# Weight block loads moved from the SP queue to the GpSimd queue in a matmul kernel with split bf16 weights

A Trainium2 kernel in raw Bass, reviewed for correctness before it was run.

## The reference

~~~python
import numpy as np
import jax
import jax.numpy as jnp
def _softmax(x, axis=-1):
    return jax.nn.softmax(x, axis=axis)
def _gelu(x):
    return jax.nn.gelu(x, approximate=True)
def _silu(x):
    return jax.nn.silu(x)
def _sigmoid(x):
    return jax.nn.sigmoid(x)
def _layernorm(x, axis=-1, eps=1e-05):
    m = jnp.mean(x, axis=axis, keepdims=True)
    v = jnp.var(x, axis=axis, keepdims=True)
    return (x - m) / jnp.sqrt(v + eps)
def _scatter_add(tgt, idx, src, axis=0):
    return tgt.at[idx].add(src)
def _segment_sum(src, seg, n):
    return jax.ops.segment_sum(src, seg, n)
kernel_name = 'mk_rec_standalone_d1_rec_r8_a2f685'
def setup_inputs(seed: int=0):
    np.random.seed(seed)
    _w = jnp.asarray
    def _rec_inputs():
        import jax
        import jax.numpy as jnp
        _rk = jax.random.key(seed)
        r_entity_idxs = jax.random.bernoulli(jax.random.fold_in(_rk, 1), 0.5, (1024, 12500)).astype(jnp.float32)
        return r_entity_idxs
    r_entity_idxs = _rec_inputs()
    def _L0_rec_setup():
        import jax, jax.numpy as jnp
        import numpy as np
        BATCH = 256
        N_ENTITIES = 12500
        LATENT = 128
        key = jax.random.key(seed)
        k1, k2 = jax.random.split(key)
        entity_idxs = jax.random.randint(k1, (BATCH, N_ENTITIES), 0, 2).astype(jnp.float32)
        W = jax.random.normal(k2, (LATENT, N_ENTITIES), dtype=jnp.float32) * (1.0 / np.sqrt(N_ENTITIES))
        return {'entity_idxs': entity_idxs, 'W': W}
    _L0_rec_all = _L0_rec_setup()
    _L0_rec_in = {k: v for k, v in _L0_rec_all.items() if k in ('W',)}
    del _L0_rec_all
    return {'r_entity_idxs': r_entity_idxs, 'L0_rec_W': _L0_rec_in['W']}
def reference(r_entity_idxs, L0_rec_W):
    import jax
    import jax.numpy as jnp
    def _L0_rec_ref(entity_idxs, W):
        import jax, jax.numpy as jnp
        import numpy as np
        BATCH = 256
        N_ENTITIES = 12500
        LATENT = 128
        entities = jnp.einsum('be,le->bl', entity_idxs, W)
        s = jnp.sum(entity_idxs, axis=1)
        s_safe = jnp.where(s != 0, s, 1.0)
        scale = jnp.where(s != 0, 1.0 / s_safe, 1.0)
        return entities * scale[:, None]
    y = _L0_rec_ref(r_entity_idxs, L0_rec_W)
    return y
_drawn_inputs = setup_inputs
def setup_inputs(seed=0):
    import zlib
    import numpy as np
    out = dict(_drawn_inputs(seed))
    spreads = {}
    factors = {}
    for name, (base, spread) in spreads.items():
        noise = np.random.default_rng([zlib.crc32(name.encode()), seed]).standard_normal(out[name].shape)
        drawn = base * np.exp(spread * noise) if base else spread * noise
        out[name] = jnp.asarray(drawn.astype(out[name].dtype))
    for name, factor in factors.items():
        out[name] = (out[name] * factor).astype(out[name].dtype)
    return out
~~~

## The kernel before

This version passed the check below.

~~~python
from contextlib import ExitStack
import concourse.bass as bass
from concourse import mybir
F32 = mybir.dt.float32
BF16 = mybir.dt.bfloat16
U16 = mybir.dt.uint16
I32 = mybir.dt.int32
ALU = mybir.AluOpType
ACT = mybir.ActivationFunctionType
AX = mybir.AxisListType
P = 128
T = 8
CHUNK = 2
CHUNKS = T // CHUNK
SLOTS = 2
LOW, TOP = 0, 1
PARTS = 3
PIECE = 2
def rec_kernel(nc, x_t, w_t, out):
    E, B = x_t.shape
    L = w_t.shape[1]
    BANKS = B // P
    PIECES = BANKS // PIECE
    USERS = PIECE * P
    BLOCKS = E // (P * T)
    head_rows = E - BLOCKS * P * T
    head = [(r, min(P, head_rows - r)) for r in range(0, head_rows, P)]
    HEAD = len(head)
    ONES = PARTS * L
    N = ONES + 1
    LOADS = [(q, 0, T) for q in range(PIECES - 2)]
    LOADS += [(PIECES - 2, j, j + T // 2) for j in range(0, T, T // 2)]
    LOADS += [(PIECES - 1, j, j + CHUNK) for j in range(0, T, CHUNK)]
    LAST_COL = BLOCKS * CHUNKS
    CHECKS = LAST_COL + 2 * len(LOADS)
    assert BLOCKS % 2 == 0 and BLOCKS >= 4 and HEAD == 2 and N < 512 and B % USERS == 0
    x_blocks = x_t[head_rows:E, :].rearrange("(n p j) b -> n p j b", p=P, j=T)
    w_blocks = w_t[head_rows:E, :].rearrange("(n p j) l -> n p j l", p=P, j=T)
    with ExitStack() as ctx:
        def sb(name, shape, dt):
            return ctx.enter_context(nc.sbuf_tensor(name, shape, dt))
        def sem(name):
            return ctx.enter_context(nc.semaphore(name))
        x_sb = sb("x_sb", [P, SLOTS, T, B], F32)
        w_raw = sb("w_raw", [P, SLOTS, T, L], F32)
        w_rest = sb("w_rest", [P, T, L], F32)
        w_parts = sb("w_parts", [P, SLOTS, T, N], BF16)
        low_max = sb("low_max", [P, CHECKS], F32)
        act_out = sb("act_out", [P, 2, CHUNK * B], BF16)
        any_low = sb("any_low", [P, 1], BF16)
        one = sb("one", [P, 1], BF16)
        inexact = sb("inexact", [1, 1], I32)
        row_sum = sb("row_sum", [P, BANKS, 3], F32)
        y_sum = sb("y_sum", [P, BANKS, L], F32)
        y = sb("y", [P, BANKS, L], F32)
        w_full = sb("w_full", [P, SLOTS, T, L + 1], F32)
        acc = ctx.enter_context(nc.psum_tensor("acc", [P, BANKS, 512], F32))
        x_top = x_sb[:, :, :, :].bitcast(BF16).rearrange("p s j (b h) -> p s j b h", h=2)[:, :, :, :, TOP]
        x_low = x_sb[:, :, :, :].bitcast(U16).rearrange("p s j (b h) -> p s j b h", h=2)[:, :, :, :, LOW]
        w_top = w_raw[:, :, :, :].bitcast(BF16).rearrange("p s j (l h) -> p s j l h", h=2)[:, :, :, :, TOP]
        rest_top = w_rest[:, :, :].bitcast(BF16).rearrange("p j (l h) -> p j l h", h=2)[:, :, :, TOP]
        def part(s, k, rows=P, tiles=slice(0, T)):
            return w_parts[0:rows, s, tiles, k * L:(k + 1) * L]
        WHOLE = [(P, slice(0, T))]
        SHORT = [(rows, slice(k, k + 1)) for k, (_, rows) in enumerate(head)]
        def chunk(c):
            return slice(c * CHUNK, (c + 1) * CHUNK)
        def users(q):
            return slice(q * USERS, (q + 1) * USERS)
        def bank(b):
            return slice(b * P, (b + 1) * P)
        x_in = [[sem(f"x_in_{s}_{c}") for c in range(CHUNKS)] for s in range(SLOTS)]
        w_in = [sem(f"w_in_{s}") for s in range(SLOTS)]
        x_head_in = [sem(f"x_head_in_{k}") for k in range(HEAD)]
        w_head_in = sem("w_head_in")
        last_in = [sem(f"last_in_{k}") for k in range(len(LOADS))]
        ones_set = sem("ones_set")
        hi_done = sem("hi_done")
        rest_done = sem("rest_done")
        mid_done = sem("mid_done")
        split_done = sem("split_done")
        products_done = sem("products_done")
        dve_checked = sem("dve_checked")
        act_checked = sem("act_checked")
        bank_full = sem("bank_full")
        lo_out = sem("lo_out")
        mid_added = sem("mid_added")
        sum_step = sem("sum_step")
        inverse_done = sem("inverse_done")
        y_summed = sem("y_summed")
        y_ready = sem("y_ready")
        y_out = sem("y_out")
        low_known = sem("low_known")
        low_summed = sem("low_summed")
        path_known = sem("path_known")
        full_in = [sem(f"full_in_{s}") for s in range(SLOTS)]
        full_used = sem("full_used")
        full_bank = sem("full_bank")
        full_step = sem("full_step")
        full_ready = sem("full_ready")
        full_out = sem("full_out")
        block = ctx.enter_context(nc.Block())
        @block.gpsimd
        def _(pool):
            nc.gpsimd.memset(w_parts[:, :, :, ONES:N], 1.0)
            nc.gpsimd.memset(w_full[:, :, :, L:L + 1], 1.0)
            nc.gpsimd.memset(one[:, :], 1.0)
            nc.gpsimd.memset(low_max[:, :], 0.0).then_inc(ones_set, 1)
        @block.sync
        def _(sp):
            def load_w(m, s):
                sp.dma_start(w_raw[:, s, :, :].rearrange("p j l -> p (j l)"),
                             w_blocks[m - 1].rearrange("p j l -> p (j l)")).then_inc(w_in[s], 16)
            def load_x(m, s, c):
                sp.dma_start(x_sb[:, s, chunk(c), :].rearrange("p j b -> p (j b)"),
                             x_blocks[m - 1, :, chunk(c), :].rearrange("p j b -> p (j b)")).then_inc(x_in[s][c], 16)
            def free_chunk(m, c):
                sp.wait_ge(products_done, m * CHUNKS + c + 1)
                sp.wait_ge(act_checked if c % 2 else dve_checked, m * CHUNKS + c + 1)
            def load_x_head(k):
                row, rows = head[k]
                sp.dma_start(x_sb[0:rows, 0, k, :], x_t[row:row + rows, :]).then_inc(x_head_in[k], 16)
            load_x_head(0)
            for k, (row, rows) in enumerate(head):
                sp.dma_start(w_raw[0:rows, 0, k, :], w_t[row:row + rows, :]).then_inc(w_head_in, 16)
            load_x_head(1)
            load_w(1, 1)
            load_x(1, 1, 0)
            load_x(1, 1, 1)
            sp.wait_ge(split_done, 1)
            load_w(2, 0)
            load_x(1, 1, 2)
            load_x(1, 1, 3)
            with sp.Fori(1, BLOCKS // 2) as i:
                for s in range(SLOTS):
                    m = 2 * i + s
                    sp.wait_ge(split_done, m)
                    load_w(m + 1, 1 - s)
                    for c in range(CHUNKS):
                        free_chunk(m - SLOTS, c)
                        load_x(m, s, c)
            for c in range(CHUNKS):
                free_chunk(BLOCKS - SLOTS, c)
            for k, (q, j, end) in enumerate(LOADS):
                sp.dma_start(x_sb[:, 0, j:end, users(q)],
                             x_blocks[BLOCKS - 1, :, j:end, users(q)]).then_inc(last_in[k], 16)
            for q in range(PIECES):
                sp.wait_ge(y_ready, (q + 1) * PIECE)
                sp.dma_start(out[users(q), :].rearrange("(b p) l -> p b l", p=P),
                             y[:, q * PIECE:(q + 1) * PIECE, :]).then_inc(y_out, 16)
            sp.wait_ge(path_known, 1)
            with sp.If(sp.value_load(inexact[0:1, 0:1], min_val=0, max_val=1) != 0):
                def load_full(n, s):
                    sp.dma_start(w_full[:, s, :, 0:L], w_blocks[n]).then_inc(full_in[s], 16)
                    sp.dma_start(x_sb[:, s, :, :], x_blocks[n]).then_inc(full_in[s], 16)
                load_full(0, 0)
                load_full(1, 1)
                with sp.Fori(1, BLOCKS // 2) as i:
                    for s in range(SLOTS):
                        sp.wait_ge(full_used, 2 * i + s - 1)
                        load_full(2 * i + s, s)
                sp.wait_ge(full_used, BLOCKS - 1)
                for k, (row, rows) in enumerate(head):
                    sp.dma_start(w_full[0:rows, 0, k, 0:L], w_t[row:row + rows, :]).then_inc(full_in[0], 16)
                    sp.dma_start(x_sb[0:rows, 0, k, :], x_t[row:row + rows, :]).then_inc(full_in[0], 16)
                sp.wait_ge(y_out, 16 * PIECES)
                sp.wait_ge(full_ready, BANKS)
                sp.dma_start(out.rearrange("(b p) l -> p b l", p=P), y[:, :, :]).then_inc(full_out, 16)
                sp.wait_ge(full_out, 16)
            sp.wait_ge(y_out, 16 * PIECES)
        @block.scalar
        def _(act):
            def hi(s, shape=WHOLE):
                for rows, tiles in shape:
                    op = nc.scalar.activation(part(s, 0, rows, tiles), w_top[0:rows, s, tiles, :], ACT.Copy)
                op.then_inc(hi_done, 1)
            def mid(m, s, shape=WHOLE):
                act.wait_ge(rest_done, m + 1)
                for rows, tiles in shape:
                    op = nc.scalar.activation(part(s, 1, rows, tiles), rest_top[0:rows, tiles, :], ACT.Copy)
                op.then_inc(mid_done, 1)
            def low_sum(low, rows, buf, col, count):
                tiles, n = low.shape[1:]
                nc.scalar.activation(act_out[0:rows, buf, 0:tiles * n].rearrange("p (j b) -> p j b", j=tiles), low,
                                     ACT.Copy, accum_out=low_max[0:rows, bass.ds(col, 1)]).then_inc(act_checked, count)
            def check(m, s, c, landed):
                act.wait_ge(act_checked, m * CHUNKS + c - 3)
                act.wait_ge(x_in[s][c], landed)
                low_sum(x_low[:, s, chunk(c), :], P, c // 2, m * CHUNKS + c, 2)
            def step(m, s, x_landed, w_landed):
                act.wait_ge(w_in[1 - s], w_landed)
                act.wait_ge(products_done, m * CHUNKS)
                hi(1 - s)
                check(m, s, 1, x_landed)
                mid(m + 1, 1 - s)
                check(m, s, 3, x_landed)
            act.wait_ge(w_head_in, 16 * HEAD)
            hi(0, SHORT)
            mid(0, 0, SHORT)
            act.wait_ge(ones_set, 1)
            act.wait_ge(x_head_in[1], 16)
            low_sum(x_low[0:head[1][1], 0, 1:2, :], head[1][1], 0, 1, CHUNKS)
            act.wait_ge(w_in[1], 16)
            hi(1)
            mid(1, 1)
            with act.Fori(0, BLOCKS // 2 - 1) as i:
                step(2 * i + 1, 1, 16 * (i + 1), 16 * (i + 1))
                step(2 * i + 2, 0, 16 * (i + 1), 16 * (i + 2))
            step(BLOCKS - 1, 1, 16 * (BLOCKS // 2), 16 * (BLOCKS // 2))
            def lo_to_sbuf(b):
                act.wait_ge(bank_full, b + 1)
                nc.scalar.activation(y_sum[:, b, :], acc[:, b, 2 * L:3 * L], ACT.Copy).then_inc(lo_out, 1)
            def scale(b):
                act.wait_ge(y_summed, b + 1)
                act.wait_ge(inverse_done, b // PIECE + 1)
                nc.scalar.activation(y[:, b, :], y_sum[:, b, :], ACT.Copy,
                                     scale=row_sum[:, b, 2:3]).then_inc(y_ready, 1)
            def check_last(k):
                q, j, end = LOADS[k]
                act.wait_ge(act_checked, LAST_COL - 1 + k if k else LAST_COL - 2)
                act.wait_ge(last_in[k], 16)
                low_sum(x_low[:, 0, j:end, bank(q * PIECE + 1)], P, k % 2, LAST_COL + 2 * k + 1, 1)
            for k, (q, j, end) in enumerate(LOADS):
                if k < len(LOADS) - 1:
                    check_last(k)
                if j == 0 and q:
                    scale((q - 1) * PIECE)
                if end == T:
                    for b in range(q * PIECE, (q + 1) * PIECE):
                        lo_to_sbuf(b)
            scale(BANKS - PIECE)
            check_last(len(LOADS) - 1)
        @block.vector
        def _(dve):
            def rest(m, s, shape=WHOLE):
                dve.wait_ge(hi_done, m + 1)
                for rows, tiles in shape:
                    op = nc.vector.tensor_tensor(w_rest[0:rows, tiles, :], w_raw[0:rows, s, tiles, :],
                                                 part(s, 0, rows, tiles), ALU.subtract)
                op.then_inc(rest_done, 1)
            def lo(m, s, shape=WHOLE):
                dve.wait_ge(mid_done, m + 1)
                for rows, tiles in shape:
                    op = nc.vector.tensor_tensor(part(s, 2, rows, tiles), w_rest[0:rows, tiles, :],
                                                 part(s, 1, rows, tiles), ALU.subtract)
                op.then_inc(split_done, 1)
            def low_largest(low, rows, col, count):
                nc.vector.tensor_reduce(low_max[0:rows, bass.ds(col, 1)], low, AX.XY, ALU.max).then_inc(
                    dve_checked, count)
            def check(m, s, c, landed):
                dve.wait_ge(x_in[s][c], landed)
                low_largest(x_low[:, s, chunk(c), :], P, m * CHUNKS + c, 2)
            def step(m, s, x_landed):
                dve.wait_ge(split_done, m + 1)
                rest(m + 1, 1 - s)
                check(m, s, 0, x_landed)
                lo(m + 1, 1 - s)
                check(m, s, 2, x_landed)
            rest(0, 0, SHORT)
            lo(0, 0, SHORT)
            dve.wait_ge(ones_set, 1)
            dve.wait_ge(x_head_in[0], 16)
            low_largest(x_low[0:head[0][1], 0, 0:1, :], head[0][1], 0, CHUNKS)
            dve.wait_ge(split_done, 1)
            rest(1, 1)
            lo(1, 1)
            with dve.Fori(0, BLOCKS // 2 - 1) as i:
                step(2 * i + 1, 1, 16 * (i + 1))
                step(2 * i + 2, 0, 16 * (i + 1))
            step(BLOCKS - 1, 1, 16 * (BLOCKS // 2))
            def row_sum_is_zero(q, col):
                banks = slice(q * PIECE, (q + 1) * PIECE)
                return nc.vector.tensor_scalar(row_sum[:, banks, 0], acc[:, banks, col], 0.0, None, ALU.is_equal)
            def safe_row_sum(q, col):
                banks = slice(q * PIECE, (q + 1) * PIECE)
                return nc.vector.tensor_tensor(row_sum[:, banks, 1], acc[:, banks, col], row_sum[:, banks, 0], ALU.add)
            def inverse_row_sum(q):
                banks = slice(q * PIECE, (q + 1) * PIECE)
                return nc.vector.reciprocal(row_sum[:, banks, 2], row_sum[:, banks, 1])
            def add_part(b, k):
                return nc.vector.tensor_tensor(y_sum[:, b, :], acc[:, b, k * L:(k + 1) * L], y_sum[:, b, :], ALU.add)
            def finish(q):
                b, c = q * PIECE, q * PIECE + 1
                dve.wait_ge(lo_out, b + 1)
                add_part(b, 1).then_inc(mid_added, 1)
                dve.wait_ge(lo_out, c + 1)
                row_sum_is_zero(q, ONES).then_inc(sum_step, 1)
                add_part(c, 1).then_inc(mid_added, 1)
                dve.wait_ge(sum_step, 2 * q + 1)
                safe_row_sum(q, ONES).then_inc(sum_step, 1)
                dve.wait_ge(mid_added, b + 1)
                add_part(b, 0).then_inc(y_summed, 1)
                dve.wait_ge(sum_step, 2 * q + 2)
                inverse_row_sum(q).then_inc(inverse_done, 1)
                dve.wait_ge(mid_added, c + 1)
                add_part(c, 0).then_inc(y_summed, 1)
                dve.wait_ge(inverse_done, q + 1)
                dve.wait_ge(y_summed, c + 1)
                nc.vector.tensor_scalar(y[:, c, :], y_sum[:, c, :], row_sum[:, c, 2:3], None,
                                        ALU.mult).then_inc(y_ready, 1)
            def check_last(k):
                q, j, end = LOADS[k]
                dve.wait_ge(last_in[k], 16)
                low_largest(x_low[:, 0, j:end, bank(q * PIECE)], P, LAST_COL + 2 * k, 1)
            for k, (q, j, end) in enumerate(LOADS):
                if k < len(LOADS) - 1:
                    check_last(k)
                if end == T:
                    finish(q)
            check_last(len(LOADS) - 1)
            dve.wait_ge(act_checked, LAST_COL + len(LOADS))
            dve.wait_ge(dve_checked, LAST_COL + len(LOADS))
            nc.vector.tensor_reduce(any_low[:, :], low_max[:, :], AX.X, ALU.max).then_inc(low_known, 1)
            dve.wait_ge(low_summed, 1)
            nc.vector.tensor_scalar(inexact[0:1, 0:1], acc[0:1, 0, N:N + 1], 0.0, None,
                                    ALU.is_gt).then_inc(path_known, 1)
            dve.wait_ge(path_known, 1)
            with dve.If(dve.value_load(inexact[0:1, 0:1], min_val=0, max_val=1) != 0):
                dve.wait_ge(y_out, 16 * PIECES)
                for q in range(PIECES):
                    dve.wait_ge(full_bank, (q + 1) * PIECE)
                    row_sum_is_zero(q, L).then_inc(full_step, 1)
                    dve.wait_ge(full_step, 3 * q + 1)
                    safe_row_sum(q, L).then_inc(full_step, 1)
                    dve.wait_ge(full_step, 3 * q + 2)
                    inverse_row_sum(q).then_inc(full_step, 1)
                    dve.wait_ge(full_step, 3 * q + 3)
                    for b in range(q * PIECE, (q + 1) * PIECE):
                        nc.vector.tensor_scalar(y[:, b, :], acc[:, b, 0:L], row_sum[:, b, 2:3], None,
                                                ALU.mult).then_inc(full_ready, 1)
        @block.tensor
        def _(pe):
            def product(s, j, rows, b, first=False, last=False):
                return nc.tensor.matmul(acc[:, b, 0:N], x_top[0:rows, s, j, b * P:(b + 1) * P],
                                        w_parts[0:rows, s, j, :], start=first, stop=last)
            def step(m, s, x_landed):
                pe.wait_ge(split_done, m + 1)
                for c in range(CHUNKS):
                    pe.wait_ge(x_in[s][c], x_landed)
                    for j in range(c * CHUNK, (c + 1) * CHUNK):
                        for b in range(BANKS):
                            mm = product(s, j, P, b)
                    mm.then_inc(products_done, 1)
            pe.wait_ge(ones_set, 1)
            pe.wait_ge(split_done, 1)
            for k, (row, rows) in enumerate(head):
                pe.wait_ge(x_head_in[k], 16)
                for b in range(BANKS):
                    mm = product(0, k, rows, b, first=k == 0)
            mm.then_inc(products_done, CHUNKS)
            with pe.Fori(0, BLOCKS // 2 - 1) as i:
                step(2 * i + 1, 1, 16 * (i + 1))
                step(2 * i + 2, 0, 16 * (i + 1))
            step(BLOCKS - 1, 1, 16 * (BLOCKS // 2))
            pe.wait_ge(split_done, BLOCKS + 1)
            for k, (q, first, end) in enumerate(LOADS):
                pe.wait_ge(last_in[k], 16)
                for b in range(q * PIECE, (q + 1) * PIECE):
                    for j in range(first, end):
                        mm = product(0, j, P, b, last=j == T - 1)
                    if end == T:
                        mm.then_inc(bank_full, 1)
            pe.wait_ge(low_known, 1)
            nc.tensor.matmul(acc[0:1, 0, N:N + 1], any_low[:, :], one[:, :], start=True,
                             stop=True).then_inc(low_summed, 1)
            pe.wait_ge(path_known, 1)
            with pe.If(pe.value_load(inexact[0:1, 0:1], min_val=0, max_val=1) != 0):
                def product_full(s, j, rows, b, first, last):
                    return nc.tensor.matmul(acc[:, b, 0:L + 1], x_sb[0:rows, s, j, b * P:(b + 1) * P],
                                            w_full[0:rows, s, j, :], start=first, stop=last)
                def multiply_full(s, landed, first):
                    pe.wait_ge(full_in[s], landed)
                    for j in range(T):
                        for b in range(BANKS):
                            mm = product_full(s, j, P, b, first and j == 0, False)
                    mm.then_inc(full_used, 1)
                multiply_full(0, 32, True)
                multiply_full(1, 32, False)
                with pe.Fori(1, BLOCKS // 2) as i:
                    for s in range(SLOTS):
                        multiply_full(s, 32 * i + 32, False)
                pe.wait_ge(full_in[0], 32 * (BLOCKS // 2) + 32 * HEAD)
                for b in range(BANKS):
                    for k, (row, rows) in enumerate(head):
                        mm = product_full(0, k, rows, b, False, k == HEAD - 1)
                    mm.then_inc(full_bank, 1)
def kernel(r_entity_idxs, L0_rec_W):
    import numpy as np
    import concourse.bacc as bacc
    from concourse.bass_utils import run_bass_kernel_spmd
    nc = bacc.Bacc("TRN2", target_bir_lowering=False, num_devices=1)
    arrays = {"x_t": np.ascontiguousarray(np.asarray(r_entity_idxs).T),
              "w_t": np.ascontiguousarray(np.asarray(L0_rec_W).T)}
    x_t = nc.dram_tensor("x_t", arrays["x_t"].shape, F32, kind="ExternalInput").ap()
    w_t = nc.dram_tensor("w_t", arrays["w_t"].shape, F32, kind="ExternalInput").ap()
    out = nc.dram_tensor("out", (x_t.shape[1], w_t.shape[1]), F32, kind="ExternalOutput").ap()
    rec_kernel(nc, x_t, w_t, out)
    result = run_bass_kernel_spmd(nc, [arrays], core_ids=[0])
    return result.results[0]["out"]
~~~

## The change

The change takes the streaming loads of `w_raw` off the SP queue and issues them from GpSimd, after its start-up memsets and in its own `Fori`, behind the same `split_done` waits. SP then streams only the activations. An x chunk can be fetched as soon as `free_chunk` says its slot is free, without waiting for the weight split of the preceding block. Block order, slot parity and semaphore counts are kept.

~~~diff
--- before.py
+++ after.py
@@ -105,13 +105,21 @@
             nc.gpsimd.memset(w_parts[:, :, :, ONES:N], 1.0)
             nc.gpsimd.memset(w_full[:, :, :, L:L + 1], 1.0)
             nc.gpsimd.memset(one[:, :], 1.0)
             nc.gpsimd.memset(low_max[:, :], 0.0).then_inc(ones_set, 1)
+            def load_w(m, s):
+                pool.dma_start(w_raw[:, s, :, :].rearrange("p j l -> p (j l)"),
+                               w_blocks[m - 1].rearrange("p j l -> p (j l)")).then_inc(w_in[s], 16)
+            load_w(1, 1)
+            pool.wait_ge(split_done, 1)
+            load_w(2, 0)
+            with pool.Fori(1, BLOCKS // 2) as i:
+                for s in range(SLOTS):
+                    m = 2 * i + s
+                    pool.wait_ge(split_done, m)
+                    load_w(m + 1, 1 - s)
         @block.sync
         def _(sp):
-            def load_w(m, s):
-                sp.dma_start(w_raw[:, s, :, :].rearrange("p j l -> p (j l)"),
-                             w_blocks[m - 1].rearrange("p j l -> p (j l)")).then_inc(w_in[s], 16)
             def load_x(m, s, c):
                 sp.dma_start(x_sb[:, s, chunk(c), :].rearrange("p j b -> p (j b)"),
                              x_blocks[m - 1, :, chunk(c), :].rearrange("p j b -> p (j b)")).then_inc(x_in[s][c], 16)
             def free_chunk(m, c):
@@ -123,20 +131,15 @@
             load_x_head(0)
             for k, (row, rows) in enumerate(head):
                 sp.dma_start(w_raw[0:rows, 0, k, :], w_t[row:row + rows, :]).then_inc(w_head_in, 16)
             load_x_head(1)
-            load_w(1, 1)
             load_x(1, 1, 0)
             load_x(1, 1, 1)
-            sp.wait_ge(split_done, 1)
-            load_w(2, 0)
             load_x(1, 1, 2)
             load_x(1, 1, 3)
             with sp.Fori(1, BLOCKS // 2) as i:
                 for s in range(SLOTS):
                     m = 2 * i + s
-                    sp.wait_ge(split_done, m)
-                    load_w(m + 1, 1 - s)
                     for c in range(CHUNKS):
                         free_chunk(m - SLOTS, c)
                         load_x(m, s, c)
             for c in range(CHUNKS):
~~~

## The check

The check is the build for the chip, then a run in the instruction-level simulator with its race detector on. The run must end, and the outputs must be finite and agree with the reference within bounds. The ways it can end:

A. it passes
B. a data race: two accesses to the same memory (SBUF, PSUM or DRAM) that nothing orders, a PSUM bank conflict among them
C. a semaphore race: a wait that different increments can meet, or an increment or clear that is not ordered with a wait and can change what the wait sees
D. deadlock or hang: instructions wait on each other for ever, whether the build finds the cycle, the simulator stops, or the run times out
E. NaN or inf turns up in an output or on the way
F. wrong values: finite, but they differ from the reference by more than the check allows
G. a read of memory that was never written or still holds another tile's data, or an access out of bounds
H. the build refuses the kernel: no space, an operand or instruction that the hardware rules do not allow, or a check of the builder such as low-precision accumulation
I. the chip stops the program with an error

## The review, before the run

Sizes: E=12500, B=1024, L=128. This gives BLOCKS=12, a head of 128+84 rows, CHUNKS=4, BANKS=8, N=385 and eight LOADS.

**w_raw on the new queue.** `load_w(1, 1)` fills a slot nobody has used. `load_w(2, 0)` waits for `split_done` 1. That follows `lo(0)`, hence `mid(0)`, `rest(0)` and `hi(0)`, so every head read of slot 0 is over. In the loop m runs 2..11, and `pool.wait_ge(split_done, m)` means block m-1, the slot's last holder, is split. Safe.

**w_in counts.** Slot 1 receives blocks 1,3,…,11 and slot 0 receives 2,4,…,12, six loads and 96 each. The last ACT waits ask for 96 on both. A slot's next load follows a split that itself followed ACT's wait, so two loads never share a semaphore in flight. Safe.

**Deadlock.** Pool waits only on `split_done`. The split of block m needs `w_in` and `products_done`. Products need x loads, which wait only on products and checks of earlier blocks. No cycle.

**Build and space.** SBUF use is about 113 KiB per partition. These are plain fp32 copies with no cast or transpose, which GpSimd may issue. `w_full` and `w_parts` memsets do not overlap `w_raw`.

**x_sb, steady state.** For m ≥ 3, `load_x(m, s, c)` follows `free_chunk(m - 2, c)`. PE reads every chunk, DVE checks even ones and ACT odd ones. Checked counts after block m reach 4m+2 and 4m+4, against waits of 4m+c+1. Each chunk waits for both of its readers. Safe, and the same holds for the LOADS after `free_chunk(10, c)`.

**x_sb, first reuse of slot 0: the place that deserves least trust.** The head does not follow the even/odd rule. Its two row groups sit at j=0 and j=1, both inside chunk 0. DVE checks j=0. ACT checks j=1 with `low_sum(x_low[0:head[1][1], 0, 1:2, :], head[1][1], 0, 1, CHUNKS)`, which increments `act_checked`.

At i=1, s=0, m=2, c=0, SP runs `free_chunk(0, 0)`. It waits for `products_done` ≥ 1 and, since c is even, `dve_checked` ≥ 1. It does not wait for `act_checked`. It then issues `load_x(2, 0, 0)`, which overwrites `x_sb[:, 0, 0:2, :]`, including the bytes ACT reads on partitions 0..83.

Other routes that might order the pair:
- `products_done` comes from PE, which waited on `ones_set`, `split_done` 1 and both `x_head_in`. `split_done` 1 depends on ACT's `mid(0)`, which is before the head `low_sum`.
- `dve_checked` comes from DVE after `lo(0)`, and ACT's part in that again ends at `mid(0)`.
- `load_x(1, 1, *)` has no waits. The wait on `act_checked` comes only at c=1, after chunk 0 has been issued.

Before the change SP executed `sp.wait_ge(split_done, m)` with m=2 ahead of this load. That needs `lo(1)`, hence `mid(1, 1)`, which ACT runs after the head `low_sum`. The wait looked as if it served only `load_w`, but it also carried this ordering. Pool now has it and passes nothing to SP.

In time, PE's 16 head matmuls plus DMA latency probably let ACT's roughly 1 µs read finish first. Values would then be right, but a detector that follows semaphores sees a read and a DMA write with no order.

**Numerics and PSUM.** Matmul order, start flags and the exact-path test are untouched.

**Remaining doubt.** A detector that flags only overlap in simulated time would let it pass.

A 9%, B 85%, C 2%, D 1%, E 0.5%, F 1%, G 0.5%, H 1%, I 0%.

Forecast: B

## The result

The version failed with a data race.

~~~text
RaceCondition: Single-core race (core 0)
WRITE(x_sb) without proper synchronization with prior op READ(x_sb) which is Activation instruction #5, but this WRITE is only synchronized with Activation instructions through #4. The current op is SDMA packets on HWDGE queue of SP (qSPDynamicHW) engines 0,1,2,3,4,5,6,7,8,9,10,11,12,13,14,15 (#8 on engine 0).
Prior Instruction I-294 : ACT Activation out=[dt.bfloat16@act_out_set:[[4096, 84], [1, 1024]], dt.float32@low_max_set+1:[[64, 84], [1, 1]]] in=[dt.uint16@x_sb_set+2048:[[32768, 84], [2, 1024]], 0, 1, 0] func=ActivationFunctionType.Copy  update:S[act_checked]+=4
Current Instruction I-119 :  SP DMACopy out=[dt.float32@x_sb_set:[[16384, 128], [1, 2048]], R64[SP_bcreg0_lo:SP_bcreg0_hi]] in=[dt.float32@x_t_set:R[SP_tmp_117][[8192, 128], [1, 2048]], R64[SP_bcreg0_lo:SP_bcreg0_hi]] queue=qSPDynamicHW mode=Copy oob_is_err=True cce_op=AluOpType.bypass single_packet=False ant_dge_precooked=True  update:S[x_in_0_0]+=16
~~~

## The repair

A later version passed the same check. Against the failing version:

~~~diff
--- before.py
+++ after.py
@@ -136,6 +136,7 @@
             load_x(1, 1, 1)
             load_x(1, 1, 2)
             load_x(1, 1, 3)
+            sp.wait_ge(act_checked, CHUNKS)
             with sp.Fori(1, BLOCKS // 2) as i:
                 for s in range(SLOTS):
                     m = 2 * i + s
~~~

## Why

The fault is a missing order between ACT's check of the second head row group and the first reload of slot 0, chunk 0 of `x_sb`.

**The two accesses.** The message's read has `in=[dt.uint16@x_sb_set+2048:[[32768, 84], [2, 1024]]`. Offset 2048 in uint16 elements is 4096 bytes, one row of 1024 fp32. That is slot 0, j=1, on the 84 rows of `head[1]`. The `update:S[act_checked]+=4` is the `CHUNKS` count of the head `low_sum`.

The write is 2048 fp32 on 128 partitions at offset 0 and increments `x_in_0_0`. That is `load_x(m, 0, 0)`, covering j=0 and j=1. Its first issue is loop trip i=1, s=0, m=2, c=0.

**Why nothing orders them.** For c=0, `free_chunk(0, 0)` waits for `products_done` ≥ 1 and `dve_checked` ≥ 1. The line `sp.wait_ge(act_checked if c % 2 else dve_checked, m * CHUNKS + c + 1)` assumes that DVE alone checks an even chunk. For the head, DVE checks j=0 and ACT checks j=1, both inside chunk 0.

PE carries some ACT progress to SP through `split_done` 1, and DVE through its wait on `mid_done` 1, but both reach only to `mid(0, 0, SHORT)`. Counted from one, `hi(0, SHORT)` and `mid(0, 0, SHORT)` are ACT instructions 1 to 4, and the head `low_sum` is 5. That fits "Activation instruction #5" and "only synchronized with Activation instructions through #4".

**What the change removed.** The earlier version ran `sp.wait_ge(split_done, m)` with m=2 before this load. Count 2 needs `lo(1, 1)`, hence `mid(1, 1)`, which follows the head `low_sum` on ACT. Moving that wait to `pool` with `load_w` took the order away from SP. The removed `sp.wait_ge(split_done, 1)` would not have been enough, since count 1 needs only `mid(0, 0, SHORT)`. Issuing `w_raw` from GpSimd is not itself at fault.

**The repair.** The one added line is `sp.wait_ge(act_checked, CHUNKS)`, placed before SP's `Fori`. ACT's first increment of `act_checked` is the head's single +4, and its later ones come after it on the same queue. The count therefore reaches 4 exactly when the head read has completed, and every reload of slot 0 of `x_sb` comes after the wait.

This cures the fault: the wait names the reader directly. Once is enough, because for blocks 1 to 10 the even/odd split of chunks holds and `free_chunk` waits for PE and for the one engine that checks the chunk. Block 12 is split by bank instead, and its slot, like that of block 11, is reloaded only on the exact path, after `path_known`.

The wait adds no cycle. The head `low_sum` needs the head loads, the head split and `ones_set`, none of which depends on SP going past this point. The four `load_x(1, 1, c)` come before it and are not delayed.

**Not settled.** The message does not say whether the two accesses overlapped in simulated time, and no output values are shown.

## On a chip

It can do harm: by the code nothing holds the DMA until ACT's read ends, and the Trainium skill, in "DMA: Bandwidth & Descriptors", has waits made only on the issuing sequencer, never by the DMA engines. If the write came first, the check would read low halves of block 2 in place of head rows and could miss an inexact head value, so that the kernel keeps the short path wrongly. With the 0.0 and 1.0 inputs here every low half is zero, so the output would stay right; no chip run is shown.

## The review in hindsight

The forecast and the cause were both right. The deciding step was to notice that "The head does not follow the even/odd rule" and then to test `free_chunk(0, 0)` with m=2, c=0 against that exception. Tracing the other routes to SP back as far as `mid(0)` gave the bound that the tool later printed.

One point could have been firmer. The review said "Values would then be right" on timing alone. The stronger reason is in the code: the racing read serves only the low-half check, `products_done` orders PE's reads, and the reference draws 0.0 and 1.0, whose low 16 bits are zero. Even a lost race would leave these outputs unchanged, which would have been a firmer ground for the low chance given to wrong values.

## What to carry to other kernels

When a load moves to another queue, take each wait that moves with it and list everything it ordered on the old queue, later instructions included. A wait that seems to serve only the next load may be the only order for an access to another buffer, as `split_done` was here for ACT's read of the head rows in `x_sb`. Check the first reuse of every buffer apart from the steady loop, because prologue data may be read by engines that the loop's release rule does not name. A direct wait on the reader's own semaphore survives such moves better than order borrowed from an unrelated chain.
